# Channel-major x buffer with paired input loads, larger output stores, and reordered load and store issue

A Trainium2 kernel in raw Bass, reviewed for correctness before it was run.

## The reference

~~~python
import numpy as np
import jax
import jax.numpy as jnp
def _softmax(x, axis=-1):
    return jax.nn.softmax(x, axis=axis)
def _gelu(x):
    return jax.nn.gelu(x, approximate=True)
def _silu(x):
    return jax.nn.silu(x)
def _sigmoid(x):
    return jax.nn.sigmoid(x)
def _layernorm(x, axis=-1, eps=1e-05):
    m = jnp.mean(x, axis=axis, keepdims=True)
    v = jnp.var(x, axis=axis, keepdims=True)
    return (x - m) / jnp.sqrt(v + eps)
def _scatter_add(tgt, idx, src, axis=0):
    return tgt.at[idx].add(src)
def _segment_sum(src, seg, n):
    return jax.ops.segment_sum(src, seg, n)
kernel_name = 'mk_cond_seq_d1_seqx_r2_edeae8'
def setup_inputs(seed: int=0):
    np.random.seed(seed)
    _w = jnp.asarray
    def _rec_inputs():
        import jax
        import jax.numpy as jnp
        _rk = jax.random.key(seed)
        x = -0.000125 + 0.9999 * jax.random.normal(jax.random.fold_in(_rk, 1), (16, 512, 512), jnp.float32)
        _lenS = 512 - jax.random.randint(jax.random.fold_in(_rk, 7), (16,), 0, max(1, 512 // 4) + 1, jnp.int32)
        _lenS2 = 512 - jax.random.randint(jax.random.fold_in(_rk, 8), (16,), 0, max(1, 512 // 4) + 1, jnp.int32)
        cond_256 = 0.0061147 + 1.02565 * jax.random.normal(jax.random.fold_in(_rk, 11), (16, 128), jnp.float32)
        return (x, cond_256)
    x, cond_256 = _rec_inputs()
    def _L0_cond_setup():
        import jax, jax.numpy as jnp
        import numpy as np
        DIM = 512
        BN = 128
        H = 128
        DELTA_SCALE = 0.1
        key = jax.random.key(seed)
        ks = jax.random.split(key, 10)
        B, L = (16, 1024)
        def init(k, shape, fan_in):
            bound = 1.0 / np.sqrt(fan_in)
            return jax.random.uniform(k, shape, jnp.float32, -bound, bound)
        return {'x': jax.random.normal(ks[0], (B, L, DIM), jnp.float32), 'h_lang': jax.random.normal(ks[1], (B, H), jnp.float32), 'Wd': init(ks[2], (BN, DIM), DIM), 'bd': init(ks[3], (BN,), DIM), 'Wu': init(ks[4], (DIM, BN), BN), 'bu': init(ks[5], (DIM,), BN), 'Wdd': init(ks[6], (BN * DIM, H), H), 'bdd': init(ks[7], (BN * DIM,), H), 'Wdu': init(ks[8], (DIM * BN, H), H), 'bdu': init(ks[9], (DIM * BN,), H)}
    _L0_cond_all = _L0_cond_setup()
    _L0_cond_in = {k: v for k, v in _L0_cond_all.items() if k in ('Wd', 'bd', 'Wu', 'bu', 'Wdd', 'bdd', 'Wdu', 'bdu')}
    del _L0_cond_all
    return {'x': x, 'cond_256': cond_256, 'L0_cond_Wd': _L0_cond_in['Wd'], 'L0_cond_bd': _L0_cond_in['bd'], 'L0_cond_Wu': _L0_cond_in['Wu'], 'L0_cond_bu': _L0_cond_in['bu'], 'L0_cond_Wdd': _L0_cond_in['Wdd'], 'L0_cond_bdd': _L0_cond_in['bdd'], 'L0_cond_Wdu': _L0_cond_in['Wdu'], 'L0_cond_bdu': _L0_cond_in['bdu']}
def reference(x, cond_256, L0_cond_Wd, L0_cond_bd, L0_cond_Wu, L0_cond_bu, L0_cond_Wdd, L0_cond_bdd, L0_cond_Wdu, L0_cond_bdu):
    import jax
    import jax.numpy as jnp
    def _L0_cond_ref(x, h_lang, Wd, bd, Wu, bu, Wdd, bdd, Wdu, bdu):
        import jax, jax.numpy as jnp
        import numpy as np
        DIM = 512
        BN = 128
        H = 128
        DELTA_SCALE = 0.1
        B, L, D = x.shape
        dWd = ((h_lang @ Wdd.T + bdd) * DELTA_SCALE).reshape(B, BN, D)
        dWu = ((h_lang @ Wdu.T + bdu) * DELTA_SCALE).reshape(B, D, BN)
        Wd_b = Wd + dWd
        Wu_b = Wu + dWu
        down = jax.nn.relu(jnp.einsum('bld,bnd->bln', x, Wd_b) + bd)
        up = jnp.einsum('bln,bdn->bld', down, Wu_b) + bu
        return x + up
    x = _L0_cond_ref(x, cond_256, L0_cond_Wd, L0_cond_bd, L0_cond_Wu, L0_cond_bu, L0_cond_Wdd, L0_cond_bdd, L0_cond_Wdu, L0_cond_bdu)
    return x
_drawn_inputs = setup_inputs
def setup_inputs(seed=0):
    import zlib
    import numpy as np
    out = dict(_drawn_inputs(seed))
    spreads = {}
    factors = {'L0_cond_bd': 4.969}
    for name, (base, spread) in spreads.items():
        noise = np.random.default_rng([zlib.crc32(name.encode()), seed]).standard_normal(out[name].shape)
        drawn = base * np.exp(spread * noise) if base else spread * noise
        out[name] = jnp.asarray(drawn.astype(out[name].dtype))
    for name, factor in factors.items():
        out[name] = (out[name] * factor).astype(out[name].dtype)
    return out
~~~

## The kernel before

This version passed the check below.

~~~python
from contextlib import ExitStack
import concourse.bass as bass
from concourse import mybir
BATCH, SEQ, DIM, NECK, COND = 16, 512, 512, 128, 128
P = 128
DCH = DIM // P
QUAD = 32
NQ = P // QUAD
BANK = 512
PER = BANK // QUAD
TILE = NQ * BANK
TILES = NECK * DIM // TILE
CH_TILES = TILES // DCH
RING = 4
GEN_BANKS = 2
MAIN_BANKS = 4
XSEMS = 8
PAIR = BATCH // CH_TILES
DELTA_SCALE = 0.1
def build(nc, wdd, wdu, bases, small, x, out):
    f32 = mybir.dt.float32
    ALU = mybir.AluOpType
    ACT = mybir.ActivationFunctionType
    with ExitStack() as ctx:
        def sbuf(name, shape):
            return ctx.enter_context(nc.sbuf_tensor(name, shape, f32))
        def sem(name):
            return ctx.enter_context(nc.semaphore(name))
        x_sb = sbuf("x_sb", [P, BATCH, DCH, SEQ])
        neck = sbuf("neck", [P, BATCH, DCH * NECK])
        wu = sbuf("wu", [P, 2, BATCH, P])
        ring = sbuf("ring", [P, RING, TILE])
        turned = sbuf("turned", [P, 2, BANK])
        base = sbuf("base", [P, DIM])
        small_sb = sbuf("small_sb", [P, QUAD + 1 + DCH])
        cond_t = small_sb[:, 0:QUAD]
        bd_col = small_sb[:, QUAD:QUAD + 1]
        BU = QUAD + 1
        raw = wu[:, 1].rearrange("p b n -> p (b n)").rearrange("p (k n) -> p k n", k=4)
        gen_ps = [ctx.enter_context(nc.psum_tensor(f"gen_ps{n}", [P, BANK], f32)) for n in range(GEN_BANKS)]
        main_ps = [ctx.enter_context(nc.psum_tensor(f"main_ps{n}", [P, SEQ], f32)) for n in range(MAIN_BANKS)]
        bases_loaded = sem("bases_loaded")
        small_loaded = sem("small_loaded")
        tile_loaded = [sem(f"tile_loaded{n}") for n in range(RING)]
        x_loaded = [sem(f"x_loaded{n}") for n in range(XSEMS)]
        base_made = sem("base_made")
        generated = sem("generated")
        gen_turned = sem("gen_turned")
        weights_ready = sem("weights_ready")
        down_done = sem("down_done")
        relu_done = sem("relu_done")
        up_done = sem("up_done")
        out_ready = sem("out_ready")
        out_stored = sem("out_stored")
        block = ctx.enter_context(nc.Block())
        @block.sync
        def _(sp):
            for s in range(RING):
                sp.dma_start(ring[:, s, :], wdd[s]).then_inc(tile_loaded[s], 16)
            with sp.Fori(1, TILES // RING) as i:
                for s in range(RING):
                    sp.wait_ge(generated, (i - 1) * RING + (s + 1))
                    sp.dma_start(ring[:, s, :], wdd[i * RING + s]).then_inc(tile_loaded[s], 16)
            for k in range(CH_TILES):
                for r in range(PAIR):
                    b = PAIR * k + r
                    if b >= XSEMS:
                        sp.wait_ge(x_loaded[b % XSEMS], 16 * (b // XSEMS))
                    sp.dma_start(x_sb[:, b].rearrange("p c l -> p (c l)"), x[b]).then_inc(x_loaded[b % XSEMS], 16)
                sp.wait_ge(generated, TILES + k - RING + 1)
                sp.dma_start(ring[:, k % RING, :], wdu[k]).then_inc(tile_loaded[k % RING], 16)
            with sp.Fori(CH_TILES // RING, TILES // RING) as i:
                for s in range(RING):
                    sp.wait_ge(generated, i * RING + (TILES - RING + s + 1))
                    sp.dma_start(ring[:, s, :], wdu[i * RING + s]).then_inc(tile_loaded[s], 16)
        @block.tensor
        def _(pe):
            def generate(g, slot, bank, loads, refill):
                pe.wait_ge(tile_loaded[slot], loads * 16)
                if refill:
                    pe.wait_ge(gen_turned, g + (1 - GEN_BANKS))
                for j in range(NQ):
                    last = nc.tensor.matmul(gen_ps[bank][QUAD * j:QUAD * j + QUAD, :], cond_t,
                                            ring[:, slot, j * BANK:(j + 1) * BANK], start=True, stop=True)
                last.then_inc(generated, 1)
            pe.wait_ge(small_loaded, 16)
            for g in range(RING):
                generate(g, g, g % GEN_BANKS, 1, g >= GEN_BANKS)
            with pe.Fori(1, TILES // RING) as i:
                for s in range(RING):
                    generate(i * RING + s, s, s % GEN_BANKS, i + 1, True)
            pe.wait_ge(weights_ready, TILES)
            for k in range(CH_TILES):
                for b in range(PAIR * k, PAIR * k + PAIR):
                    pe.wait_ge(x_loaded[b % XSEMS], 16 * (b // XSEMS + 1))
                    if b >= MAIN_BANKS:
                        pe.wait_ge(relu_done, b - MAIN_BANKS + 1)
                    for c in range(DCH):
                        last = nc.tensor.matmul(main_ps[b % MAIN_BANKS][:, :],
                                                neck[:, b, c * NECK:(c + 1) * NECK], x_sb[:, b, c, :],
                                                start=(c == 0), stop=(c == DCH - 1))
                    last.then_inc(down_done, 1)
                g = TILES + k
                generate(g, g % RING, g % GEN_BANKS, g // RING + 1, True)
            pe.wait_ge(relu_done, BATCH)
            for c in range(DCH):
                pe.wait_ge(weights_ready, TILES + (c + 1) * CH_TILES)
                for k in range(CH_TILES):
                    if c < DCH - 1:
                        g = TILES + (c + 1) * CH_TILES + k
                        generate(g, g % RING, g % GEN_BANKS, g // RING + 1, True)
                    for b in range(PAIR * k, PAIR * k + PAIR):
                        u = c * BATCH + b
                        if u >= MAIN_BANKS:
                            pe.wait_ge(out_ready, u - MAIN_BANKS + 1)
                        nc.tensor.matmul(main_ps[u % MAIN_BANKS][:, :], wu[:, c % 2, b, :],
                                         neck[:, b, :], start=True, stop=True).then_inc(up_done, 1)
        @block.vector
        def _(dve):
            def make_base(which):
                nc.vector.scalar_tensor_tensor(out=base[:, :], in0=raw[:, 2 * which + 1, :], scalar=DELTA_SCALE,
                                               in1=raw[:, 2 * which, :], op0=ALU.mult, op1=ALU.add)\
                    .then_inc(base_made, 1)
                dve.wait_ge(base_made, which + 1)
            def turn(g, bank):
                dve.wait_ge(generated, g + 1)
                nc.vector.transpose(turned[:, bank, :], gen_ps[bank][:, :]).then_inc(gen_turned, 1)
                dve.wait_ge(gen_turned, g + 1)
            def place(dst, bank, base_cols):
                delta = turned[:, bank, :].rearrange("p (q b) -> p b q", b=QUAD)[:, 0:BATCH, :]
                nc.vector.scalar_tensor_tensor(out=dst, in0=delta, scalar=DELTA_SCALE,
                                               in1=base_cols.unsqueeze(1).to_broadcast([P, BATCH, PER]),
                                               op0=ALU.mult, op1=ALU.add).then_inc(weights_ready, 1)
            dve.wait_ge(bases_loaded, 16)
            make_base(0)
            with dve.Fori(0, TILES // GEN_BANKS) as i:
                for s in range(GEN_BANKS):
                    turn(i * GEN_BANKS + s, s)
                    col = i * (GEN_BANKS * PER) + s * PER
                    place(neck[:, :, bass.ds(col, PER)], s, base[:, bass.ds(col, PER)])
            dve.wait_ge(weights_ready, TILES)
            make_base(1)
            with dve.Fori(0, CH_TILES // GEN_BANKS) as i:
                for s in range(GEN_BANKS):
                    turn(i * GEN_BANKS + (TILES + s), s)
                    col = i * (GEN_BANKS * PER) + s * PER
                    place(wu[:, 0, :, bass.ds(col, PER)], s, base[:, bass.ds(col, PER)])
            for c in range(DCH):
                with dve.Fori(0, CH_TILES // GEN_BANKS) as i:
                    for s in range(GEN_BANKS):
                        if c < DCH - 1:
                            turn(i * GEN_BANKS + (TILES + (c + 1) * CH_TILES + s), s)
                            col = i * (GEN_BANKS * PER) + s * PER
                            place(wu[:, (c + 1) % 2, :, bass.ds(col, PER)], s,
                                  base[:, bass.ds(col + (c + 1) * P, PER)])
                        for r in range(PAIR):
                            n = s * PAIR + r
                            dve.wait_ge(up_done, i * MAIN_BANKS + (c * BATCH + n + 1))
                            xo = x_sb[:, bass.ds(i * MAIN_BANKS + n, 1), c, :].rearrange("p b l -> p (b l)")
                            nc.vector.scalar_tensor_tensor(out=xo, in0=main_ps[n][:, :],
                                                           scalar=small_sb[:, BU + c:BU + c + 1], in1=xo,
                                                           op0=ALU.add, op1=ALU.add).then_inc(out_ready, 1)
        @block.scalar
        def _(act):
            act.dma_start(small_sb[:, :], small).then_inc(small_loaded, 16)
            act.dma_start(wu[:, 1].rearrange("p b n -> p (b n)"), bases).then_inc(bases_loaded, 16)
            act.wait_ge(small_loaded, 16)
            with act.Fori(0, BATCH // MAIN_BANKS) as i:
                for s in range(MAIN_BANKS):
                    act.wait_ge(down_done, i * MAIN_BANKS + (s + 1))
                    dst = neck[:, bass.ds(i * MAIN_BANKS + s, 1), :].rearrange("p b n -> p (b n)")
                    nc.scalar.activation(dst, main_ps[s][:, :], ACT.Relu, bias=bd_col).then_inc(relu_done, 1)
            for c in range(DCH):
                for k in range(BATCH // PAIR):
                    act.wait_ge(out_ready, c * BATCH + (k + 1) * PAIR)
                    act.dma_start(out[c, k].rearrange("p (b l) -> p b l", b=PAIR),
                                  x_sb[:, k * PAIR:(k + 1) * PAIR, c, :]).then_inc(out_stored, 16)
            act.wait_ge(out_stored, 16 * DCH * BATCH // PAIR)
def kernel(x, cond_256, L0_cond_Wd, L0_cond_bd, L0_cond_Wu, L0_cond_bu, L0_cond_Wdd, L0_cond_bdd,
           L0_cond_Wdu, L0_cond_bdu):
    import numpy as np
    import concourse.bacc as bacc
    from concourse.bass_utils import run_bass_kernel_spmd
    def lay(a):
        return np.ascontiguousarray(a)
    Wd, bd, Wu, bu, Wdd, bdd, Wdu, bdu = (np.asarray(a) for a in (
        L0_cond_Wd, L0_cond_bd, L0_cond_Wu, L0_cond_bu, L0_cond_Wdd, L0_cond_bdd, L0_cond_Wdu, L0_cond_bdu))
    wdd = Wdd.reshape(CH_TILES, PER, DCH, NQ, QUAD, COND).transpose(2, 0, 5, 3, 1, 4)
    wdu = Wdu.reshape(TILES, PER, NQ, QUAD, COND).transpose(0, 4, 2, 1, 3)
    bases = [a.reshape(NECK, DCH, P).transpose(2, 1, 0).reshape(P, DIM) for a in (Wd, bdd)]
    bases += [a.reshape(DIM, NECK).T for a in (Wu, bdu)]
    pad = np.zeros((COND, QUAD - BATCH), np.float32)
    arrays = {
        "wdd": lay(wdd.reshape(TILES, COND, TILE)),
        "wdu": lay(wdu.reshape(TILES, COND, TILE)),
        "bases": lay(np.concatenate([bases[0], bases[1], bases[2], bases[3]], axis=1)),
        "small": lay(np.concatenate([np.asarray(cond_256).T, pad, bd[:, None], bu.reshape(DCH, P).T], axis=1)),
        "x": lay(np.asarray(x).transpose(0, 2, 1).reshape(BATCH, DCH, P, SEQ).transpose(0, 2, 1, 3)
                 .reshape(BATCH, P, DCH * SEQ)),
    }
    nc = bacc.Bacc("TRN2", target_bir_lowering=False, num_devices=1, dynamic_dma_scratch_size=8192)
    args = [nc.dram_tensor(n, a.shape, mybir.dt.from_np(a.dtype), kind="ExternalInput").ap()
            for n, a in arrays.items()]
    out = nc.dram_tensor("out", (DCH, BATCH // PAIR, P, PAIR * SEQ), mybir.dt.float32, kind="ExternalOutput").ap()
    build(nc, *args, out)
    got = run_bass_kernel_spmd(nc, [arrays], core_ids=[0]).results[0]["out"]
    got = got.reshape(DCH, BATCH // PAIR, P, PAIR, SEQ).transpose(1, 3, 4, 0, 2)
    return lay(got.reshape(BATCH, SEQ, DIM))
~~~

## The change

The resident x buffer becomes `[P, DCH, BATCH, SEQ]`, so that several batch rows of one output channel lie side by side and can leave in one DMA. Input arrives as eight two-batch loads, each with its own semaphore, and each load is issued one step ahead of use, the first before the last four down-weight tiles. Output leaves in four-batch stores for the first three channels and two-batch stores for the last. The scalar queue holds back the later stores of channel 2 until the last weight tile has landed, so that these stores do not compete with the weight loads.

~~~diff
--- before.py
+++ after.py
@@ -13,10 +13,11 @@
 CH_TILES = TILES // DCH
 RING = 4
 GEN_BANKS = 2
 MAIN_BANKS = 4
-XSEMS = 8
 PAIR = BATCH // CH_TILES
+GROUP = 2 * PAIR
+HELD = 2 * GROUP
 DELTA_SCALE = 0.1
 def build(nc, wdd, wdu, bases, small, x, out):
     f32 = mybir.dt.float32
     ALU = mybir.AluOpType
@@ -25,9 +26,9 @@
         def sbuf(name, shape):
             return ctx.enter_context(nc.sbuf_tensor(name, shape, f32))
         def sem(name):
             return ctx.enter_context(nc.semaphore(name))
-        x_sb = sbuf("x_sb", [P, BATCH, DCH, SEQ])
+        x_sb = sbuf("x_sb", [P, DCH, BATCH, SEQ])
         neck = sbuf("neck", [P, BATCH, DCH * NECK])
         wu = sbuf("wu", [P, 2, BATCH, P])
         ring = sbuf("ring", [P, RING, TILE])
         turned = sbuf("turned", [P, 2, BANK])
@@ -41,9 +42,9 @@
         main_ps = [ctx.enter_context(nc.psum_tensor(f"main_ps{n}", [P, SEQ], f32)) for n in range(MAIN_BANKS)]
         bases_loaded = sem("bases_loaded")
         small_loaded = sem("small_loaded")
         tile_loaded = [sem(f"tile_loaded{n}") for n in range(RING)]
-        x_loaded = [sem(f"x_loaded{n}") for n in range(XSEMS)]
+        x_loaded = [sem(f"x_loaded{n}") for n in range(BATCH // PAIR)]
         base_made = sem("base_made")
         generated = sem("generated")
         gen_turned = sem("gen_turned")
         weights_ready = sem("weights_ready")
@@ -54,20 +55,24 @@
         out_stored = sem("out_stored")
         block = ctx.enter_context(nc.Block())
         @block.sync
         def _(sp):
+            def load_x(k):
+                sp.dma_start(x_sb[:, :, k * PAIR:(k + 1) * PAIR, :].rearrange("p c b l -> p c (b l)"),
+                             x[k]).then_inc(x_loaded[k], 16)
             for s in range(RING):
                 sp.dma_start(ring[:, s, :], wdd[s]).then_inc(tile_loaded[s], 16)
-            with sp.Fori(1, TILES // RING) as i:
+            with sp.Fori(1, TILES // RING - 1) as i:
                 for s in range(RING):
                     sp.wait_ge(generated, (i - 1) * RING + (s + 1))
                     sp.dma_start(ring[:, s, :], wdd[i * RING + s]).then_inc(tile_loaded[s], 16)
+            load_x(0)
+            for t in range(TILES - RING, TILES):
+                sp.wait_ge(generated, t - RING + 1)
+                sp.dma_start(ring[:, t % RING, :], wdd[t]).then_inc(tile_loaded[t % RING], 16)
             for k in range(CH_TILES):
-                for r in range(PAIR):
-                    b = PAIR * k + r
-                    if b >= XSEMS:
-                        sp.wait_ge(x_loaded[b % XSEMS], 16 * (b // XSEMS))
-                    sp.dma_start(x_sb[:, b].rearrange("p c l -> p (c l)"), x[b]).then_inc(x_loaded[b % XSEMS], 16)
+                if k + 1 < BATCH // PAIR:
+                    load_x(k + 1)
                 sp.wait_ge(generated, TILES + k - RING + 1)
                 sp.dma_start(ring[:, k % RING, :], wdu[k]).then_inc(tile_loaded[k % RING], 16)
             with sp.Fori(CH_TILES // RING, TILES // RING) as i:
                 for s in range(RING):
@@ -90,15 +95,15 @@
                 for s in range(RING):
                     generate(i * RING + s, s, s % GEN_BANKS, i + 1, True)
             pe.wait_ge(weights_ready, TILES)
             for k in range(CH_TILES):
+                pe.wait_ge(x_loaded[k], 16)
                 for b in range(PAIR * k, PAIR * k + PAIR):
-                    pe.wait_ge(x_loaded[b % XSEMS], 16 * (b // XSEMS + 1))
                     if b >= MAIN_BANKS:
                         pe.wait_ge(relu_done, b - MAIN_BANKS + 1)
                     for c in range(DCH):
                         last = nc.tensor.matmul(main_ps[b % MAIN_BANKS][:, :],
-                                                neck[:, b, c * NECK:(c + 1) * NECK], x_sb[:, b, c, :],
+                                                neck[:, b, c * NECK:(c + 1) * NECK], x_sb[:, c, b, :],
                                                 start=(c == 0), stop=(c == DCH - 1))
                     last.then_inc(down_done, 1)
                 g = TILES + k
                 generate(g, g % RING, g % GEN_BANKS, g // RING + 1, True)
@@ -155,9 +160,9 @@
                                   base[:, bass.ds(col + (c + 1) * P, PER)])
                         for r in range(PAIR):
                             n = s * PAIR + r
                             dve.wait_ge(up_done, i * MAIN_BANKS + (c * BATCH + n + 1))
-                            xo = x_sb[:, bass.ds(i * MAIN_BANKS + n, 1), c, :].rearrange("p b l -> p (b l)")
+                            xo = x_sb[:, c, bass.ds(i * MAIN_BANKS + n, 1), :].rearrange("p b l -> p (b l)")
                             nc.vector.scalar_tensor_tensor(out=xo, in0=main_ps[n][:, :],
                                                            scalar=small_sb[:, BU + c:BU + c + 1], in1=xo,
                                                            op0=ALU.add, op1=ALU.add).then_inc(out_ready, 1)
         @block.scalar
@@ -169,14 +174,20 @@
                 for s in range(MAIN_BANKS):
                     act.wait_ge(down_done, i * MAIN_BANKS + (s + 1))
                     dst = neck[:, bass.ds(i * MAIN_BANKS + s, 1), :].rearrange("p b n -> p (b n)")
                     nc.scalar.activation(dst, main_ps[s][:, :], ACT.Relu, bias=bd_col).then_inc(relu_done, 1)
-            for c in range(DCH):
-                for k in range(BATCH // PAIR):
-                    act.wait_ge(out_ready, c * BATCH + (k + 1) * PAIR)
-                    act.dma_start(out[c, k].rearrange("p (b l) -> p b l", b=PAIR),
-                                  x_sb[:, k * PAIR:(k + 1) * PAIR, c, :]).then_inc(out_stored, 16)
-            act.wait_ge(out_stored, 16 * DCH * BATCH // PAIR)
+            def store(c, b, n):
+                act.wait_ge(out_ready, c * BATCH + b + n)
+                act.dma_start(out[c, b // GROUP, :, b % GROUP:b % GROUP + n, :],
+                              x_sb[:, c, b:b + n, :]).then_inc(out_stored, 16)
+            for c in range(DCH - 1):
+                for b in range(0, BATCH, GROUP):
+                    if c == DCH - 2 and b == BATCH - HELD:
+                        act.wait_ge(tile_loaded[RING - 1], 16 * (2 * TILES // RING))
+                    store(c, b, GROUP)
+            for b in range(0, BATCH, PAIR):
+                store(DCH - 1, b, PAIR)
+            act.wait_ge(out_stored, 16 * ((DCH - 1) * BATCH // GROUP + BATCH // PAIR))
 def kernel(x, cond_256, L0_cond_Wd, L0_cond_bd, L0_cond_Wu, L0_cond_bu, L0_cond_Wdd, L0_cond_bdd,
            L0_cond_Wdu, L0_cond_bdu):
     import numpy as np
     import concourse.bacc as bacc
@@ -194,15 +205,15 @@
         "wdd": lay(wdd.reshape(TILES, COND, TILE)),
         "wdu": lay(wdu.reshape(TILES, COND, TILE)),
         "bases": lay(np.concatenate([bases[0], bases[1], bases[2], bases[3]], axis=1)),
         "small": lay(np.concatenate([np.asarray(cond_256).T, pad, bd[:, None], bu.reshape(DCH, P).T], axis=1)),
-        "x": lay(np.asarray(x).transpose(0, 2, 1).reshape(BATCH, DCH, P, SEQ).transpose(0, 2, 1, 3)
-                 .reshape(BATCH, P, DCH * SEQ)),
+        "x": lay(np.asarray(x).transpose(0, 2, 1).reshape(BATCH // PAIR, PAIR, DCH, P, SEQ)
+                 .transpose(0, 3, 2, 1, 4).reshape(BATCH // PAIR, P, DCH, PAIR * SEQ)),
     }
     nc = bacc.Bacc("TRN2", target_bir_lowering=False, num_devices=1, dynamic_dma_scratch_size=8192)
     args = [nc.dram_tensor(n, a.shape, mybir.dt.from_np(a.dtype), kind="ExternalInput").ap()
             for n, a in arrays.items()]
-    out = nc.dram_tensor("out", (DCH, BATCH // PAIR, P, PAIR * SEQ), mybir.dt.float32, kind="ExternalOutput").ap()
+    out = nc.dram_tensor("out", (DCH, BATCH // GROUP, P, GROUP, SEQ), mybir.dt.float32, kind="ExternalOutput").ap()
     build(nc, *args, out)
     got = run_bass_kernel_spmd(nc, [arrays], core_ids=[0]).results[0]["out"]
-    got = got.reshape(DCH, BATCH // PAIR, P, PAIR, SEQ).transpose(1, 3, 4, 0, 2)
+    got = got.transpose(1, 3, 4, 0, 2)
     return lay(got.reshape(BATCH, SEQ, DIM))
~~~

## The check

The check is the build for the chip, then a run in the instruction-level simulator with its race detector on. The run must end, and the outputs must be finite and agree with the reference within bounds. The ways it can end:

A. it passes
B. a data race: two accesses to the same memory (SBUF, PSUM or DRAM) that nothing orders, a PSUM bank conflict among them
C. a semaphore race: a wait that different increments can meet, or an increment or clear that is not ordered with a wait and can change what the wait sees
D. deadlock or hang: instructions wait on each other for ever, whether the build finds the cycle, the simulator stops, or the run times out
E. NaN or inf turns up in an output or on the way
F. wrong values: finite, but they differ from the reference by more than the check allows
G. a read of memory that was never written or still holds another tile's data, or an access out of bounds
H. the build refuses the kernel: no space, an operand or instruction that the hardware rules do not allow, or a check of the builder such as low-precision accumulation
I. the chip stops the program with an error

## The review, before the run

**Weight ring on the sync queue.** The loop is now `Fori(1, TILES // RING - 1)`, i = 1..6, covering tiles 4..27. Tiles 28..31 are unrolled with `sp.wait_ge(generated, t - RING + 1)`, thresholds 25..28. The old i = 7 trip gave `(7-1)*4+s+1` = 25..28 for the same slots. No tile is skipped or loaded twice. The wdu loads keep their thresholds: 29+k, then 37 and up.

**x loads.** `load_x(0)` precedes the unrolled tiles, and `load_x(k + 1)` runs for k = 0..6, so each of eight loads is issued once. `x_loaded` has `BATCH // PAIR` = 8 entries, each raised once by 16. PE waits `x_loaded[k]` >= 16 before both batches of pair k. No semaphore is shared by two loads, so dropping the old sync-side wait is sound.

**Deadlock in the down phase.** Load k+1 is issued before the sync wait on 29+k. At k = 4 sync needs generated >= 33, which PE reaches at its own k = 0 using x0 and wdu[0], both already issued. Later steps keep the same distance.

**The new hold on the scalar queue.** This place deserves the least trust: `act.wait_ge(tile_loaded[RING - 1], 16 * (2 * TILES // RING))`. Slot 3 receives 8 wdd and 8 wdu loads, 16 × 16 = 256, and the threshold is 16 × (64 // 4) = 256, so it is met exactly at the end.

The last slot-3 load needs generated >= 60, that is g = 59, which PE issues at c = 2, k = 3. That step depends on `tile_loaded`, `gen_turned`, `up_done` and `out_ready`, and, apart from ACT's opening loads and relus, only on PE, DVE and sync. All relus precede the hold, and only ACT waits on `out_stored`. There is no cycle. The total cannot be met by a subset of increments, and none follows it.

**Stores.** `store` waits for `out_ready` >= c*16 + b + n. DVE raises it in order u = c*16 + 4i + 2s + r, so all rows of the store are finished. Counts are 3 × 4 + 8 = 20 DMAs, 320 in total. The final wait is 16 × (48 // 4 + 8) = 320.

**x_sb hazards.** The down matmuls read `x_sb[:, c, b, :]`. The DVE in-place add writes the same rows only after `up_done`, which PE raises after all down matmuls and after every `x_loaded` wait. Each (c, b) row is rewritten once and then read only by its store.

The strided `load_x` regions interleave over c but are disjoint byte for byte. The previous version already had strided stores whose outer extent covered rows DVE was writing unordered, and it passed. A detector using coarse extents would have flagged that version.

**Layouts.** The host builds `x[k][p, c, r*512+l]` = x[2k+r, l, 128c+p], and the destination is `x_sb[p, c, 2k+r, l]`. The merge `(b l)` has steps 512 and 1 with count 512, so it is legal, and both sides are [128, 4, 1024]. `out` is (4, 4, 128, 4, 512). Index `b // GROUP`, with `b % GROUP` equal to 0 for four-row stores or 0/2 for two-row stores, stays inside. `got.transpose(1, 3, 4, 0, 2)` gives (group, row, l, c, p), which reshapes to (16, 512, 512) correctly.

**Dynamic index.** In `x_sb[:, c, bass.ds(i * MAIN_BANKS + n, 1), :]` the maximum is 3*4+3 = 15. An integer index beside a dynamic slice is already used on `wu`.

**Space.** x_sb is still 128 KiB, and no other buffer changed. The semaphore count is unchanged: eight `x_loaded` before and after. No `XSEMS` reference remains.

**PSUM.** gen_ps and main_ps reuse waits are untouched. The wu halves and the raw bases in `wu[:, 1]` keep their order.

**Numerics.** The same fp32 operations run in the same order.

Chances: A 94%, B 2%, C 1%, D 1%, E 0.2%, F 0.7%, G 0.3%, H 0.7%, I 0.1%.

Forecast: A.

## The result

The version passed the check.

## Which parts matter

Each of these was run through the same check:

- the change without its part at lines 159 to 178 (from `xo = x_sb[:, bass.ds(i * MAIN_BANKS + n, 1), c, :].rearrange("p b l ->`) of the kernel before: was refused by the build ("IndexError: For AP AP { tensor: Py(0x7fbaa12fbd80), offset: Int(0), ap: BoxedI64Pairs([[32768, 128], [8192, 4], [512, 16], [1, 512]]), const_val: None, runtime_checks: RuntimeChecks(None), dep_tracking_offset: None }, index DynSlice(start=RuntimeValue(val=BinaryOp(left=RuntimeValue(val=RegisterHandles(handles=(RegisterHandle(name="DVE_DVE___fori_742_i_snap_745", engine=DVE),)), min_val=0, max_val=3, guaranteed_mod_val=0, out_of_modulus=1), right=RuntimeValue(val=4, min_val=4, max_val=4, guaranteed_mod_val=0, out_of_modulus=4), op=mult), min_val=0, max_va")

## Why

**Axis swap and the run that decides it.** `x_sb` becomes `[P, DCH, BATCH, SEQ]`, and every access to it changes with it. With the part at lines 159 to 178 left out, the build refused the kernel. The printed pattern has free axes `[8192, 4], [512, 16], [1, 512]`, and the slice in the message is a DVE register with max_val 3, multiplied by 4. In `x_sb[:, bass.ds(i * MAIN_BANKS + n, 1), c, :]` the start reaches at least 12 on an axis of 4. The message is cut off before it states the bound, so that reading comes from the numbers. The new `x_sb[:, c, bass.ds(i * MAIN_BANKS + n, 1), :]` puts the maximum, 3*4+3 = 15, on the axis of 16.

**Weight ring.** `Fori(1, TILES // RING - 1)` covers tiles 4 to 27, and `range(TILES - RING, TILES)` covers 28 to 31 with thresholds 25 to 28, the same as the dropped trip. Had the loop kept its old bound beside the unrolled tail, four tiles would have been loaded twice and every later `tile_loaded` count would have been 16 too high (not run).

**x loads.** There are eight loads and eight semaphores, and each semaphore reaches 16 once. `pe.wait_ge(x_loaded[k], 16)` precedes both batches of pair k. Because no semaphore carries two loads, the old guard on the sync queue is no longer needed. `load_x(k + 1)` stands before the sync wait in its trip, so in trips 0 to 6 the next pair's load is issued before sync can block on that wait.

**The hold on the scalar queue.** In code order, ACT issues all its relus, then the stores of channels 0 and 1, then two stores of channel 2, and then waits for `16 * (2 * TILES // RING)` = 256 on `tile_loaded[RING - 1]`. Slot 3 receives eight `wdd` and eight `wdu` loads, 16 × 16 = 256. The last of them is issued when generated reaches 60. PE reaches that at g = 32 + 24 + 3 = 59, in its c = 2, k = 3 step.

Nothing on that path waits for ACT after its relus: `out_ready` is raised by DVE, and only ACT waits on `out_stored`. A threshold one load higher would never be met. A DVE or PE wait on the held stores, placed ahead of that step or of work it waits for, would have closed a cycle. Neither was run.

**Stores against the in-place add.** `act.wait_ge(out_ready, c * BATCH + b + n)` covers all rows of the store, since DVE raises `out_ready` in batch order within a channel. Each row is rewritten once. The rewrite follows `up_done`, which PE raises only after every down matmul (`pe.wait_ge(relu_done, BATCH)`). A threshold without `+ n` would have let a store read rows not yet updated (not run).

**Counts and layout.** Three channels of four stores plus eight stores make 20, and the last wait is 320 = 16 × 20. The two-row stores use `b % GROUP` = 0 or 2 and fill disjoint halves of a group. The host's `transpose(0, 3, 2, 1, 4)` gives partition, channel, row, column, as `load_x` expects. The final `transpose(1, 3, 4, 0, 2)` restores batch, sequence and channel.

**What the evidence does not settle.** The one run with a part left out stopped at the `xo` line, so it says nothing about the stores or the hold separately. No run tested the new load order or the pairing alone.

## On a chip

The pass does not show whether the hold, the paired loads or the larger stores gain any time on a chip; no timing was shown. The Trainium skill, "DMA: Bandwidth & Descriptors", says that DMAs from all issuing engines interleave on the same 16 DMA engines. That makes competition between stores and weight loads plausible, but does not measure it.

## The review in hindsight

The forecast of A was right. The deciding step was the hold on the scalar queue: the review counted 8 + 8 loads against 256, traced the last slot-3 load to g = 59, and saw that "All relus precede the hold, and only ACT waits on `out_stored`", which together rule out a cycle. The ring thresholds, the 320 total and the final transpose were also worked out with numbers and agree with the code.

The review worked out the dynamic index, "the maximum is 3*4+3 = 15", which fits the axis of 16. The run with lines 159 to 178 left out shows that this line had to change with the layout: the old index was refused at the build.

On interleaved strided regions the review reasoned from the earlier version's pass rather than from the detector's rules. The earlier code supports that inference, though for stores rather than loads: in the earlier version a two-batch store of channel c spanned the channel c+1 row of its first batch, which DVE could write with no wait on `out_stored`. No real flaw stands out.

## What to carry to other kernels

When the axes of a resident buffer are swapped, list every access to it on every engine and check each index's maximum against its new axis. Here the build caught a stale dynamic index, by the numbers in its message because 12 does not fit an axis of 4; axes of equal length would give no such bound to exceed. When a wait is added only to delay a queue, count all increments of its semaphore to the exact threshold. Then check that nothing on the path to the last increment waits for work queued behind the added wait.
